# A change to a kernel

A Trainium2 kernel in raw Bass. Each change is traced through the code before it is run; then its result is given, and at the end why.

## The inputs

From the reference program:

~~~python
kernel_name = 'mk_xattn_ffn_d4_seqx_r8_f45ad8'
~~~

The reference program's inputs, by name, type and shape:

~~~text
x: float32 [4, 256, 128]
ctx_1024: float32 [4, 256, 128]
_lenS2: int32 [4]
mask_BxS2_bf1: bool [4, 256]
mask_1x1xSxS2_if1: int32 [1, 1, 256, 256]
L0_xattn_W_q: float32 [128, 128]
L0_xattn_W_k: float32 [128, 128]
L0_xattn_W_v: float32 [128, 128]
L0_xattn_W_o: float32 [128, 128]
L0_ffn_shared_w1: float32 [512, 128]
L0_ffn_shared_b1: float32 [512]
L0_ffn_shared_w2: float32 [128, 512]
L0_ffn_shared_b2: float32 [128]
L0_ffn_router_w: float32 [8, 128]
L0_ffn_router_b: float32 [8]
L0_ffn_spec_w1: float32 [8, 512, 128]
L0_ffn_spec_b1: float32 [8, 512]
L0_ffn_spec_w2: float32 [8, 128, 512]
L0_ffn_spec_b2: float32 [8, 128]
L1_xattn_wq: float32 [128, 128, 8]
L1_xattn_wk: float32 [128, 128, 8]
L1_xattn_wv: float32 [128, 128, 8]
L1_xattn_bu: float32 [128, 8]
L1_xattn_bv: float32 [128, 8]
L1_xattn_wo: float32 [128, 8, 128]
L1_xattn_pos_w: float32 [128, 128]
L1_ffn_g1: float32 [128]
L1_ffn_be1: float32 [128]
L1_ffn_mix_w: float32 [128, 128]
L1_ffn_mix_b: float32 [128]
L1_ffn_g2: float32 [128]
L1_ffn_be2: float32 [128]
L1_ffn_router_w: float32 [128, 8]
L1_ffn_w1: float32 [8, 128, 512]
L1_ffn_b1: float32 [8, 512]
L1_ffn_w2: float32 [8, 512, 128]
L1_ffn_b2: float32 [8, 128]
L2_xattn_w_q: float32 [128, 128]
L2_xattn_w_k: float32 [128, 128]
L2_xattn_w_v: float32 [128, 128]
L2_xattn_w_o: float32 [128, 128]
L2_ffn_Wr: float32 [128, 8]
L2_ffn_W1: float32 [8, 128, 512]
L2_ffn_W2: float32 [8, 512, 128]
L3_xattn_Wq: float32 [128, 128]
L3_xattn_bq: float32 [128]
L3_xattn_Wk: float32 [128, 128]
L3_xattn_bk: float32 [128]
L3_xattn_Wv: float32 [128, 128]
L3_xattn_bv: float32 [128]
L3_xattn_Wo: float32 [128, 128]
L3_xattn_bo: float32 [128]
L3_ffn_wr: float32 [128, 8]
L3_ffn_br: float32 [8]
L3_ffn_w1: float32 [8, 128, 512]
L3_ffn_b1: float32 [8, 512]
L3_ffn_w2: float32 [8, 512, 128]
L3_ffn_b2: float32 [8, 128]
~~~

## The kernel

This version passes the check below. Parts that the changes do not touch are left out, as marked.

~~~python
import concourse.bass as bass
from concourse import mybir
from contextlib import ExitStack
B, S, D = 4, 256, 128
TOK = B * S
NT = TOK // 128
F, E = 512, 8
FC = F // 128
H1 = 8
BH1 = B * H1
POS = 128
PAIR = H1 // 2
UNITS = NT * PAIR
BAND = 3 * POS - 1
LEFT = POS // 2 - 1
FILLED = (LEFT + POS, LEFT + 2 * POS)
LN_EPS = 1e-5
BIG_NEG = -float(2 ** 30)
L0_NEG = -float(2 ** 32)
L1_NEG = -3.0e38
NARROW = {"a0": (8, 16, 0.25), "a2": (16, 8, float(8 ** -0.5)), "a3": (16, 8, 1.0)}
LAYER_OF = {"a0": 0, "a2": 1, "a3": 2}
# ... lines 23 to 28 stand in the diff
CAP = TOK
MORE = TOK // 128 - 1
BLOCKS = E + MORE
ROWW = 2 * D + 1
GROUPS = E + 1
WEXT = FC + D
NOWHERE = 1 << 20
def build(nc, A, out):
    fp32, bf16, i32, u8 = mybir.dt.float32, mybir.dt.bfloat16, mybir.dt.int32, mybir.dt.uint8
    fp32r = mybir.dt.float32r
    ALU, ACT, AX = mybir.AluOpType, mybir.ActivationFunctionType, mybir.AxisListType
    ctx = ExitStack()
    with ctx:
        def sb(name, shape, dt=fp32):
            return ctx.enter_context(nc.sbuf_tensor(name, shape, dt))
        made = {}
        def sem(name):
            if name not in made:
                made[name] = ctx.enter_context(nc.semaphore(name.replace(".", "_")))
            return made[name]
        narrow = {k: B * h for k, (h, _, _) in NARROW.items()}
        COUNTS = {n: [("a0", c("a0")), ("a2", c("a2")), ("a3", c("a3"))] for n, c in {
            **dict.fromkeys(("k", "kt", "v", "va", "q", "qt", "qp"), lambda k: 2), "kp": lambda k: 1,
            **dict.fromkeys(("S", "nm", "e", "ST", "pv"), lambda k: narrow[k]),
            **dict.fromkeys(("nmp", "nt", "nte", "oe", "ot", "att"), lambda k: narrow[k] // 4),
            **dict.fromkeys(("nq0", "nq1"), lambda k: 2 * narrow[k] if k != "a0" else 0),
            **dict.fromkeys(("attT", "ate", "out"), lambda k: B)}.items()}
        COUNTS |= {n: [(k, 2) for k in FFN] for n in ("lg", "lgc")}
        COUNTS |= {n: [(k, c(k)) for k in DENSE] for n, c in {
            "comb": lambda k: 2, **dict.fromkeys(("d", "ex"), lambda k: 2 * int(FFN[k][1] == 2)),
            **dict.fromkeys(("up", "h"), lambda k: 2 * FC * FFN[k][0]), **dict.fromkeys(("down", "acc", "wp"), lambda k: 2 * FFN[k][0]), "np": lambda k: 2,
            **dict.fromkeys(("cT", "cTe", "b2", "b2a"), lambda k: 0 if k == "f2" else 2)}.items()}
        halves = lambda keys: [f"{k}.{hf}" for k in keys for hf in range(2)]
        inner = lambda keys: [f"{k}.{hf}" for hf in range(2) for k in keys]
        norms = halves(("a0", "f0", "a1")) + inner(("f1", "f1b", "f1c")) + halves(("a2", "f2", "a3", "f3"))
        COUNTS |= {"mv": [(k, 1) for k in norms], "rstd": [(k, 1) for k in norms], "xn": [(k, 4) for k in norms]}
        turns = halves(("ctx", "a0", "f0", "a1")) + inner(("f1", "f1n")) + halves(("a2", "f2", "a3", "f3"))
        COUNTS |= {n: [(k, 1) for k in turns] for n in ("tr", "nT")}
        COUNTS["x"] = [("a0", B), ("a1", NT), ("a2", B), ("a3", B)]
# ... lines 68 to 74 left out
        def at(key, name, v):
            base = 0
            for k, total in COUNTS[name]:
                if k == key:
                    assert 0 < v <= total, (key, name, v)
                    return sem(name), base + v
                base += total
            raise KeyError(key)
        def mask_on_vector(key, i):
            return key == "a2" and i % 2 == 1
        def maxima_in_rows(key, g):
            return at(key, "nte", g + 1) if key == "a0" else at(key, f"nq{g % 2}", 16 * (g // 2 + 1))
# ... lines 87 to 105 left out
        half = sb("half", [128, NT])
        stats = sb("stats", [128, NT, 6])
        mv = sb("mv", [128, NT, 2])
        rstd = sb("rstd", [128, NT])
# ... lines 110 to 179 left out
        before, every = (xmw[:, 64 * i:64 * (i + 1)].bitcast(bf16) for i in range(2))
# ... lines 181 to 208 left out
        ORDER = ["a0", "f0", "a1", "f1", "a2", "f2", "a3", "f3"]
        NEXT = {"f1": "a2", "f2": "a3"}
        KV_STEP = {"f1": 8, "f2": 5}
        def bias_step(key, hf):
            return 5 if (key, hf) == ("f1", 0) else 3
        AFTER = dict(zip(ORDER, ORDER[1:]))
        BEFORE = dict(zip(ORDER[1:], ORDER))
        SLOTLOAD = {"f0": 1, "f1": 2, "f2": 3, "f3": 4}
        def x_ready(eng, key, hf=1):
# ... lines 218 to 220 left out
            elif ORDER[n - 1] in FFN:
                eng.wait_ge(*at(ORDER[n - 1], "acc", (hf + 1) * FFN[ORDER[n - 1]][0]))
# ... lines 223 to 227 left out
        def _(sp):
# ... lines 229 to 232 left out
            def expert(key, e):
                prev = {"f1": "f0", "f2": "f1", "f3": "f2"}.get(key)
                if prev and e < FFN[prev][0]:
                    sp.wait_ge(*at(prev, "down", FFN[prev][0] + e + 1))
                if key == "f3":
                    sp.dma_start(W[:, e, :], A["f3.wx"][e, :, 0:2 * F]).then_inc(sem(f"w.slot{e}"), 16)
                    return
                sp.dma_start(W[:, e, 0:F], A[f"{key}.w1"][e]).then_inc(sem(f"w.slot{e}"), 16)
                sp.dma_start(W[:, e, F:2 * F].rearrange("p (c d) -> p c d", c=FC),
                             A[f"{key}.w2"][e].rearrange("(c p) d -> p c d", p=128)).then_inc(sem(f"w.slot{e}"), 16)
# ... lines 243 to 255 left out
            def stack_out(key, side, half=None):
                cols = slice(0, TOK) if half is None else slice(512 * half, 512 * (half + 1))
                if side:
                    sp.wait_ge(*at(key, "kp", 1))
                    if key == "a3":
                        sp.wait_ge(*at("a2", "ST", narrow["a2"]))
                    elif key == "a2":
                        sp.wait_ge(sem("c.zero"), 1)
                else:
                    sp.wait_ge(*at(key, "qp", half + 1))
                sp.dma_start(scratch[side, :, :, cols], parts[:, :, cols]).then_inc(sem("st.w"), 16)
            def stack_in(key, side, half=None):
                H, d, _ = NARROW[key]
                cols = slice(0, TOK) if half is None else slice(512 * half, 512 * (half + 1))
                dst = (Qs, Ks)[side]
                sp.wait_ge(sem("st.w"), 16 * (3 * LAYER_OF[key] + (1 if side else 2 + half)))
                src = scratch[side].rearrange("(h i) c t -> i h c t", i=d)
                for r, pair in enumerate(PAIRS):
                    sp.dma_start(dst[r * d:(r + 1) * d, 0:H, cols], src[:, :, pair[side], cols])\
                      .then_inc(sem("st.k" if side else f"st.q{half}"), 16)
            def stack(key, side, half=None):
                stack_out(key, side, half)
                stack_in(key, side, half)
# ... lines 279 to 285 left out
            def maxima_to_rows(key, g):
                b, h = divmod(4 * g, NARROW[key][0])
                sp.wait_ge(*at(key, "nte", g + 1))
                sp.dma_start(Qs[MAX_ROW:MAX_ROW + 12, h:h + 4, S * b:S * (b + 1)], nmT[g % 2][0:12, :].unsqueeze(1).broadcast_to([12, 4, S]))\
                  .then_inc(sem(f"nq{g % 2}"), 16)
            stack("a0", 1)
# ... lines 292 to 294 left out
            stack("a0", 0, 0)
            stack("a0", 0, 1)
            for e in range(9):
                expert("f0", e)
# ... lines 299 to 303 left out
            sp.wait_ge(*at("a0", "pv", narrow["a0"]))
# ... lines 305 to 316 left out
                    sp.wait_ge(*ahead_done(("CVO", 0)))
                    sp.wait_ge(*ahead_done(("CVO", 1)))
                else:
                    sp.wait_ge(sem("a1.nm"), 2 * PAIR * (t - 1))
                skew = bass.AP(bands.tensor, t * 128 * H1 * BAND + POS - 1, [[H1 * BAND - 1, 128], [BAND, H1], [1, S]])
                sp.dma_start(posk[t % 2], skew).then_inc(sem(f"a1.pos{t % 2}"), 16)
            for e in range(6):
                expert("f1", e)
            band_out(0)
            expert("f1", 6)
            band_out(1)
            band_in(0)
            expert("f1", 7)
            band_in(1)
            for t in range(2, NT):
                band_out(t)
                band_in(t)
            sp.wait_ge(sem("c.zrow"), 1)
            sp.dma_start(sent.rearrange("(p r) c -> p r c", p=128),
                         zrow[:, :].unsqueeze(1).broadcast_to([128, (E + 1) * CAP // 128, ROWW])).then_inc(sem("ld.zrow"), 16)
            for key, nxt in (("a2", "f2"), ("a3", "f3")):
                stack(key, 1)
                if key == "a2":
                    own_in()
# ... lines 341 to 356 stand in the diff
            for e in range(E):
                sp.dma_start(got[e], sent[CAP * e:CAP * e + 128, :]).then_inc(sem(f"f3.got{e}"), 16)
            sp.wait_ge(sem("f3.plan"), 1)
            for j in range(MORE):
                r0 = sp.value_load(plan[0:1, j:j + 1], min_val=0, max_val=GROUPS * CAP - 128)
                sp.dma_start(got[E + j], sent[bass.ds(r0, 128), :]).then_inc(sem(f"f3.got{E + j}"), 16)
            for j in range(MORE):
                e0 = sp.value_load(plan[0:1, MORE + j:MORE + j + 1], min_val=0, max_val=E - 1)
                sp.dma_start(wmore[j], A["f3.wx"].rearrange("e p c -> p e c")[:, bass.ds(e0, 1), :].rearrange("p e c -> p (e c)"))\
                  .then_inc(sem(f"f3.w{j}"), 16)
            for i in range(3):
                sp.wait_ge(sem(f"stored{i}"), 16 * len(range(i, BLOCKS, 3)))
        @block.gpsimd
        def _(pool):
            chain = [0]
            def link(ins):
                chain[0] += 1
                ins.then_inc(sem("pool.chain"), 1)
                pool.wait_ge(sem("pool.chain"), chain[0])
            def own_rows(rows_):
                link(pool.memset(rows_, 0.0))
                for c in range(3):
                    link(pool.affine_select(out=rows_, in_=rows_, compare_op=ALU.not_equal, fill=1.0, base=-4 * c,
                                            pattern=[[-1, 4], [0, 128]], channel_multiplier=1))
            link(pool.memset(ident[:, :], 0.0))
            link(pool.affine_select(out=ident[:, :], in_=ident[:, :], compare_op=ALU.not_equal, fill=1.0, base=0,
                                    pattern=[[-1, 128]], channel_multiplier=1))
            pool.tensor_copy(identb[:, :], ident[:, :]).then_inc(sem("c.ident"), 1)
            pool.wait_ge(sem("c.ident"), 1)
            link(pool.memset(half[:, :], -0.5))
            pool.iota(keyrow[:, :], pattern=[[1, S]], base=0, channel_multiplier=0, allow_small_or_imprecise_dtypes=True)\
                .then_inc(sem("c.keyrow"), 1)
            pool.wait_ge(sem("c.keyrow"), 1)
            link(pool.iota(qpos[:, :].rearrange("p (b t) -> p b t", t=2), pattern=[[0, B], [128, 2]], base=0,
                           channel_multiplier=1, allow_small_or_imprecise_dtypes=True))
            own_rows(own[:, :, :])
            for t in nmT:
                link(pool.memset(t[:, :], 0.0))
            link(pool.memset(lowert[:, :, :], 1.0))
            pool.affine_select(out=lowert[:, :, :], in_=lowert[:, :, :], compare_op=ALU.is_gt, fill=0.0, base=0,
                               pattern=[[1, E], [-1, E]], channel_multiplier=0).then_inc(sem("c.rest"), 1)
            pool.wait_ge(sem("c.rest"), 1)
            link(pool.memset(comb[:, :, :], 1.0))
            link(pool.memset(zrow[:, 0:2 * D], 0.0))
            pool.memset(zrow[:, 2 * D:ROWW].bitcast(i32), NOWHERE).then_inc(sem("c.zrow"), 1)
            pool.wait_ge(sem("c.zrow"), 1)
            pool.memset(Va[:, :, :, :], 0.0).then_inc(sem("c.Va"), 1)
# ... lines 404 to 419 stand in the diff
                                        pattern=[[1, 128]], channel_multiplier=-1))
                flat = dict(base=0, channel_multiplier=0, allow_small_or_imprecise_dtypes=True)
                link(pool.iota(fullw, pattern=[[0, E], [128, MORE]], **{**flat, "base": 128}))
                link(pool.iota(ebase, pattern=[[CAP, E]], **flat))
                link(pool.iota(jrow, pattern=[[128, MORE], [CAP, GROUPS]], **{**flat, "base": 128}))
                link(pool.iota(jblk, pattern=[[1, MORE], [0, GROUPS]], **flat))
                link(pool.iota(jexp, pattern=[[0, MORE], [1, GROUPS]], **flat))
                link(pool.memset(jexp[:, :, E:GROUPS], 0.0))
                pool.memset(more[:, E:GROUPS], 99.0).then_inc(sem("f3.tables"), 1)
            def send_rows(hf):
                pool.wait_ge(sem("f3.idx"), hf + 1)
                pool.wait_ge(sem("f3.xc"), hf + 1)
                pool.wait_ge(sem("f3.ids"), 1)
                pool.wait_ge(sem("ld.zrow"), 16)
                for t in range(4 * hf, 4 * hf + 4):
                    pool.indirect_dma_start(sent, bass.IndirectOffsetOnAxis(idx[:, t:t + 1], 0), sends[hf][:, t - 4 * hf, :], None)\
                        .then_inc(sem("f3.sent"), 16)
            def wide_tables():
                pool.wait_ge(*at("a0", "ST", narrow["a0"]))
                pool.wait_ge(*at("a0", "attT", B))
                link(pool.memset(bstx, 0.0))
                link(pool.memset(selh, 0.0))
                for i in range(4):
# ... lines 443 to 445 left out
                        link(ins)
                ins.then_inc(sem("c.sel"), 1)
            def maxima_parts(key, groups):
                for g in groups:
                    pool.wait_ge(*at(key, "nm", 4 * g + 4))
                    if g >= 2:
                        pool.wait_ge(*at(key, "nt", g - 1))
                    f = negmax[:, g % 2]
                    p = nmp[:, g % 2].rearrange("p t (c h) -> p t c h", c=3)
                    link(pool.tensor_copy(p[:, :, 0, :], f))
                    link(pool.tensor_tensor(f, f, p[:, :, 0, :], ALU.subtract))
                    link(pool.tensor_copy(p[:, :, 1, :], f))
                    pool.tensor_tensor(p[:, :, 2, :], f, p[:, :, 1, :], ALU.subtract).then_inc(sem("nmp"), 1)
            def widen(t):
                pool.wait_ge(sem("a1.r"), 2 * (t + 1))
                r = band(t)
                main = r[:, :, LEFT:LEFT + POS]
                if t % 2:
                    pool.tensor_copy(r[:, :, LEFT + POS:], main)
                    ins = pool.tensor_copy(r[:, :, 0:LEFT], main[:, :, 0:1].broadcast_to([128, H1, LEFT]))
                else:
                    ins = pool.tensor_copy(r[:, :, 0:LEFT], main[:, :, POS - LEFT:])
                ins.then_inc(sem("a1.band"), 1)
            for name in norms:
                if name == "a1.0":
                    wide_tables()
                layer_norm_rstd(name)
                for t in {"a1.0": (0, 1), "a1.1": (2, 3, 4, 5, 6), "f1.0": (7,)}.get(name, ()):
                    widen(t)
                if name == "a0.0":
                    pool.memset(Qs[96:128, 0:8, :], 1.0).then_inc(sem("c.rows"), 1)
                    pool.wait_ge(sem("c.rows"), 1)
                if name == "f1c.1":
                    pool.wait_ge(sem("a1.pv"), UNITS)
                    own_rows(own2)
                    link(pool.memset(Va[:, :, :, :], 0.0))
                    pool.memset(big[:, 0:16384], 0.0).then_inc(sem("c.zero"), 1)
# ... lines 483 to 494 stand in the diff
                pool.wait_ge(sem("f3.y"), j + 1)
                pool.indirect_dma_start(out, bass.IndirectOffsetOnAxis(got[j][:, 2 * D:ROWW].bitcast(i32), 0), yB[j % 3], None,
                                        bounds_check=TOK - 1, oob_is_err=False).then_inc(sem(f"stored{j % 3}"), 16)
        @block.vector
        def _(dve):
            chain = [0]
            v = nc.vector
            def link(ins):
                chain[0] += 1
                ins.then_inc(sem("dve.chain"), 1)
                dve.wait_ge(sem("dve.chain"), chain[0])
            def norm_stats(key, hf, src):
                n = norms.index(f"{key}.{hf}")
                if n:
                    dve.wait_ge(*at(norms[n - 1], "xn", 4))
                for t in range(4 * hf, 4 * hf + 4):
                    ins = v.bn_stats(stats[:, t, :], src[:, t, :])
                link(ins)
                for t in range(4 * hf, 4 * hf + 4):
                    ins = v.bn_aggr(mv[:, t, :], stats[:, t, :])
                ins.then_inc(sem("mv"), 1)
            def norm_apply(key, hf, src, dst):
                dve.wait_ge(*at(f"{key}.{hf}", "rstd", 1))
                for t in range(4 * hf, 4 * hf + 4):
                    v.tensor_scalar(dst[:, t if dst is not sends[hf] else t - 4 * hf, 0:D], src[:, t, :], mv[:, t, 0:1], rstd[:, t:t + 1],
# ... lines 520 to 555 left out
            def values(key):
                H, d, _ = NARROW[key]
                dve.wait_ge(*((sem("c.Va"), 1) if key == "a0" else (sem("c.zero"), 1)))
                Vk = Va[:, :, 0:H, :]
                v.memset(Vk[:, :, :, d:d + 1], 1.0)
                for c in range(2):
# ... lines 562 to 564 left out
                    for t in range(4):
                        if key == "a3":
                            ins = v.tensor_tensor(dst[:, t], src[:, t], rows[:, 5, :].rearrange("p (h w) -> p h w", w=d), ALU.add)
# ... lines 568 to 570 left out
            def attention(key):
# ... lines 572 to 574 left out
                if key == "a0":
# ... lines 576 to 582 left out
                    masks()
                ffn_key = AFTER[key]
                L = LAG[key]
                def normalise(g):
                    b, j = g // G, g % G
                    src = bank[PVB[g % 2]][:, 256:512].rearrange("p (t h w) -> p t h w", t=2, w=32)
                    dve.wait_ge(*at(key, "ot", g + 1))
                    if g:
                        dve.wait_ge(*at(key, "att", g))
                    link(v.reciprocal(rc[:, :, :], src[:, :, :, d]))
                    if key == "a0":
                        link(v.tensor_tensor(rc[:, :, :], rc[:, :, :],
                                             qmask[:, 2 * b:2 * b + 2].unsqueeze(2).broadcast_to([128, 2, 4]), ALU.mult))
                    for t in range(2):
                        if t == 0 and b >= 2 and j == 0:
                            dve.wait_ge(*at(key, "attT", b - 1))
                        ins = v.tensor_tensor(att[b % 2][:, t, 4 * d * j:4 * d * (j + 1)].rearrange("p (h w) -> p h w", w=d),
                                              src[:, t, :, 0:d], rc[:, t, :].unsqueeze(2).broadcast_to([128, 4, d]), ALU.mult)
                    ins.then_inc(sem("att"), 1)
                def residual(b):
                    dve.wait_ge(*at(key, "out", b + 1))
                    xs = x[:, 2 * b:2 * b + 2, :]
                    ins = v.tensor_tensor(xs, xs, bank[M[0]][:, 0:256].rearrange("p (t d) -> p t d", t=2), ALU.add)
                    if key == "a3":
# ... lines 607 to 612 stand in the diff
                        dve.wait_ge(*at(key, "S", i + 1))
                        if j == 0 and g >= 2:
                            dve.wait_ge(*at(key, "nmp", g - 1))
                        if mask_on_vector(key, i):
                            if i >= 4:
                                dve.wait_ge(*at(key, "nm", i - 3))
                            for t in range(2):
                                ins = v.tensor_tensor_reduce(unused[i % 4 // 2 * 2 + t], bank[i % 2][:, 256 * t:256 * (t + 1)], madd2[:, t, :], -1.0, -L1_NEG,
                                                             ALU.add, ALU.min, negmax[:, g % 2, t, j:j + 1])
                        else:
                            ins = v.tensor_reduce(negmax[:, g % 2, :, j], bank[i % 2][:, :].rearrange("p (t k) -> p t k", t=2),
                                                  AX.X, ALU.max, negate=True)
                        ins.then_inc(sem("nm"), 1)
                    g, j = divmod(i - L - 9, 4)
                    if j == 0 and 0 <= g < n // 4:
                        normalise(g)
# ... lines 629 to 640 stand in the diff
                    if i == 2 * H + L + 11:
                        x_ready(dve, ffn_key, 0)
                        norm_stats(ffn_key, 0, x)
                    if i == 2 * H + L + 12:
                        norm_apply(ffn_key, 0, x, xn if ffn_key in DENSE else sends[0])
                    if i == 2 * H + L + 16 and ffn_key in DENSE:
                        split_input(ffn_key, 0)
                    if i == (n + L + 14 if ffn_key in DENSE else 2 * H + L + 18):
                        router(ffn_key, 0)
                    if i == 2 * H + L + 21 and ffn_key not in DENSE:
                        rows_of(0)
            def split_input(key, hf):
                cols = slice(512 * hf, 512 * (hf + 1))
                dve.wait_ge(*at(f"{'f1n' if key == 'f1' else key}.{hf}", "nT", 1))
                link(v.tensor_copy(nH[:, cols], nT[1][:, cols]))
                v.tensor_tensor(nL[:, cols], nT[1][:, cols], nH[:, cols].bitcast(fp32), ALU.subtract).then_inc(sem("np"), 1)
            def split_weights(key, u):
                e = u % FFN[key][0]
                if u >= 2:
                    dve.wait_ge(*at(key, "up", FC * (u - 1)))
                elif key != "f1":
                    before = ORDER[ORDER.index(key) - 1]
                    dve.wait_ge(*at(before, "pv", narrow[before]))
                dve.wait_ge(sem(f"w.slot{e}"), 32 * SLOTLOAD[key] if e < 8 else 32)
                link(v.tensor_copy(wH[u % 2][:, :], W[:, e, 0:F]))
                v.tensor_tensor(wL[u % 2][:, :], W[:, e, 0:F], wH[u % 2][:, :].bitcast(fp32), ALU.subtract).then_inc(sem("wp"), 1)
            def router(key, hf):
                nE, keep = FFN[key]
                ts = slice(4 * hf, 4 * hf + 4)
                n = [4, E]
                lgh, exh, selh, combh = lg[:, ts, :], ex[:, ts, :], sel[:, ts, :], comb[:, ts, 0:E]
                tmaxh, tsumh = tmax[:, ts], tsum[:, ts]
                ca, cb = cmp_a[:, ts], cmp_b[:, ts]
                dve.wait_ge(*at(key, "lg", hf + 1))
                src = bank[bank_of(f"{key}.{hf}", 0)][:, 0:4 * E].rearrange("p (t e) -> p t e", e=E)
                if key in ("f0", "f3"):
                    r = int(key == "f3")
                    v.tensor_tensor(lgh, src, rb[:, r:r + 1, :].broadcast_to([128, 4, E]), ALU.add).then_inc(sem("lgc"), 1)
# ... lines 679 to 689 left out
                link(v.tensor_tensor(ca, ca, cb, ALU.add))
                link(v.tensor_reduce(selh, ca, AX.X, ALU.add))
                if keep == 1:
                    v.tensor_scalar(oneh[:, ts, :], selh, float(keep), None, ALU.is_lt).then_inc(sem("f3.sel"), 1)
# ... lines 694 to 696 left out
                if key == "f1":
                    link(v.tensor_reduce(tsumh, exh, AX.X, ALU.add))
                link(v.tensor_tensor(selh, selh, exh, ALU.mult))
                if key != "f1":
                    link(v.tensor_reduce(tsumh, selh, AX.X, ALU.add))
                link(v.reciprocal(tsumh, tsumh))
                v.tensor_tensor(combh, selh, tsumh.unsqueeze(2).broadcast_to([128, 4, E]), ALU.mult).then_inc(sem("comb"), 1)
            def rows_of(hf):
                ts = slice(4 * hf, 4 * hf + 4)
                dve.wait_ge(sem("f3.cum"), hf + 1)
                dve.wait_ge(sem("f3.tables"), 1)
                link(v.tensor_tensor(slot, bank[M[0]][:, 0:4 * E].rearrange("p (t e) -> p t e", e=E),
                                     ebase.unsqueeze(1).broadcast_to([128, 4, E]), ALU.add))
                link(v.tensor_tensor(slot, slot, oneh[:, ts, :], ALU.mult))
                with nc.allow_low_precision(reason="whole numbers below 2^24"):
                    v.tensor_reduce(idx[:, ts], slot, AX.X, ALU.add).then_inc(sem("f3.idx"), 1)
            def plan_blocks():
# ... lines 714 to 716 left out
                link(v.tensor_reduce(more[:, 0:E], w56, AX.X, ALU.add))
                link(v.tensor_tensor(pre[:, 0:E, :], more[:, 0:E].unsqueeze(1).broadcast_to([128, E, E]), lowert[:, :, :], ALU.mult))
                link(v.tensor_copy(pre[:, E, :], more[:, 0:E]))
                link(v.tensor_reduce(first, pre, AX.X, ALU.add))
                link(v.tensor_tensor(last9, first, more, ALU.add))
# ... lines 722 to 724 left out
                link(v.scalar_tensor_tensor(rowv, first.unsqueeze(1).broadcast_to(grid), -128.0, jrow, ALU.mult, ALU.add))
                link(v.tensor_tensor(rowv, rowv, inlo, ALU.mult))
                link(v.tensor_tensor(inhi, inlo, jexp, ALU.mult))
                with nc.allow_low_precision(reason="whole numbers below 2^24"):
                    link(v.tensor_reduce(plan[:, 0:MORE], rowv, AX.X, ALU.add))
                    v.tensor_reduce(plan[:, MORE:2 * MORE], inhi, AX.X, ALU.add).then_inc(sem("f3.plan"), 1)
            def routed():
# ... lines 732 to 742 left out
                def finished(j):
# ... lines 744 to 747 left out
                    link(v.tensor_tensor(yB[j % 3], bank[4 + j % 2][:, 0:128], b2r, ALU.add))
                    v.tensor_tensor(yB[j % 3], yB[j % 3], got[j][:, D:2 * D], ALU.add).then_inc(sem("f3.y"), 1)
# ... lines 750 to 790 left out
            def position_scores(t):
                for c in range(2):
# ... lines 793 to 797 left out
                    v.tensor_tensor(band(t)[:, 4 * c:4 * c + 4, LEFT:LEFT + POS],
                                    bank[M[c]][:, :].rearrange("p (h r) -> p h r", h=4),
                                    brow[:, 512 * c:512 * (c + 1)].rearrange("p (h r) -> p h r", h=4), ALU.add).then_inc(sem("a1.r"), 1)
            def ffn(key):
                nE, keep = FFN[key]
                nxt = AFTER.get(key)
# ... lines 804 to 808 left out
                for u in range(2 * nE):
# ... lines 810 to 824 left out
                    if u:
                        dve.wait_ge(*at(key, "acc", u))
                    if e == bias_step(key, hf) + 2 and key != "f2":
                        dve.wait_ge(*at(key, "b2a", hf + 1))
                    for i in range(4):
                        t = 4 * hf + i
                        ins = v.scalar_tensor_tensor(x[:, t, :], bank[4 + u % 2][:, 128 * i:128 * (i + 1)], comb[:, t, e:e + 1],
                                                     x[:, t, :], ALU.mult, ALU.add)
                    ins.then_inc(sem("acc"), 1)
                    if key == "f0" and u >= 1 and 2 * u - 1 < len(AHEAD):
                        evacuate_ahead(2 * u - 1)
                    if e == bias_step(key, hf) + 1 and key != "f2":
                        dve.wait_ge(*at(key, "acc", u + 1))
                        dve.wait_ge(*at(key, "b2", hf + 1))
                        xs = x[:, 4 * hf:4 * hf + 4, :]
                        v.tensor_tensor(xs, xs, bank[M[1]][:, :].rearrange("p (t d) -> p t d", t=4), ALU.add)\
# ... lines 841 to 852 left out
                    if u == nE and nxt:
                        x_ready(dve, nxt, 0)
                        norm_stats(nxt, 0, x)
                    if u == nE + 1 and nxt:
                        norm_apply(nxt, 0, x, xn)
                    if u == nE + 4 and nxt in NARROW:
                        query_parts(nxt, 0)
            def wide_attention():
# ... lines 861 to 863 left out
                def negated(i):
# ... lines 865 to 870 left out
                    for j in range(2):
                        k = 2 * (i % 8) + j
                        v.tensor_tensor_reduce(negS[2 * (i % 2) + j], bank[i % 2][:, 256 * j:256 * (j + 1)], posk[t % 2][:, 2 * p + j, :],
                                               -1.0, -L1_NEG, ALU.add, ALU.min, r1[:, k:k + 1]).then_inc(sem("a1.nm"), 1)
# ... lines 875 to 878 left out
                def add_heads(i):
                    t, p = divmod(i, PAIR)
                    dve.wait_ge(sem("a1.pv"), i + 1)
                    for j in range(2):
                        k = 2 * (i % 8) + j
                        ins = v.scalar_tensor_tensor(x[:, t, :], bank[4 + i % 2][:, 128 * j:128 * (j + 1)], r2[:, k:k + 1], x[:, t, :],
                                                     ALU.mult, ALU.add)
                        if j == 0:
                            link(ins)
                    ins.then_inc(sem("a1.acc"), 1)
                    dve.wait_ge(sem("a1.acc"), i + 1)
# ... lines 890 to 902 left out
            def inner_layer(hf, stage):
                ts = slice(4 * hf, 4 * hf + 4)
# ... lines 905 to 911 left out
                elif stage == 2:
                    norm_apply("f1b", hf, xn, xm)
                    dve.wait_ge(*at(f"f1b.{hf}", "xn", 4))
                    link(v.tensor_tensor(xm[:, ts, :], xm[:, ts, :], row(0, 4), ALU.mult))
                    v.tensor_tensor(xm[:, ts, :], xm[:, ts, :], row(1, 4), ALU.add).then_inc(sem("f1.n"), 1)
                    dve.wait_ge(sem("f1.n"), hf + 1)
                    link(v.tensor_tensor(xn[:, ts, :], xn[:, ts, :], xm[:, ts, :], ALU.add))
                    link(v.tensor_tensor(xn[:, ts, :], xn[:, ts, :], row(2, 4), ALU.add))
                elif stage == 3:
                    dve.wait_ge(sem("f1.mix"), hf + 1)
                    v.tensor_tensor(xm[:, ts, :], xn[:, ts, :], bank[bank_of(f"f1.{hf}", 1)][:, :].rearrange("p (t d) -> p t d", t=4), ALU.add)\
# ... lines 923 to 925 left out
                    link(v.tensor_tensor(x[:, ts, :], x[:, ts, :], xm[:, ts, :], ALU.add))
                elif stage == 4:
                    norm_apply("f1c", hf, xm, xn)
                    dve.wait_ge(*at(f"f1c.{hf}", "xn", 4))
                    link(v.tensor_tensor(xn[:, ts, :], xn[:, ts, :], row(3, 4), ALU.mult))
                    v.tensor_tensor(xn[:, ts, :], xn[:, ts, :], row(4, 4), ALU.add).then_inc(sem("f1.n2"), 1)
# ... lines 932 to 941 left out
        def _(act):
            a = nc.scalar
            def load_table(key, func):
                i = ORDER.index(key)
                act.wait_ge(sem("c.rest"), 1)
                a.activation(warm[:, i:i + 1], half[:, 0:1], func)
# ... lines 948 to 950 left out
            def queries(key, hf):
# ... lines 952 to 954 left out
                if key == "a3":
# ... lines 956 to 964 left out
            def keep_x(hf):
                x_ready(act, "f3", hf)
                act.wait_ge(*at("f2", "down", 16))
                ts = slice(4 * hf, 4 * hf + 4)
                a.activation(sends[hf][:, :, D:2 * D], x[:, ts, :], ACT.Copy).then_inc(sem("f3.xc"), 1)
# ... lines 970 to 985 left out
            def project(key):
                for c in range(2):
                    act.wait_ge(*at(key, "k", c + 1))
                    kt = KT[:, 512 * c:512 * (c + 1)]
                    if key == "a3":
# ... lines 991 to 994 left out
            def attention(key):
                H, d, scale = NARROW[key]
                n = B * H
                if key == "a0":
# ... lines 999 to 1004 left out
                def maxima_turned(g):
                    act.wait_ge(*at(key, "nt", g + 1))
                    if g >= 2:
                        act.wait_ge(*(at(key, "ST", 4 * g - 4) if key == "a0" else maxima_in_rows(key, g - 2)))
                    a.activation(nmT[g % 2][0:12, :], bank[7][0:12, 0:256], ACT.Copy).then_inc(sem("nte"), 1)
                for i in range(n + L + 15):
                    if i >= 6 and (i - 6) % 4 == 0 and (i - 6) // 4 < n // 4:
                        maxima_turned((i - 6) // 4)
                    j = i - L
                    if 0 <= j < n:
                        act.wait_ge(*at(key, "ST", j + 1))
                        if j >= NPT:
                            act.wait_ge(*at(key, "pv", j - NPT + 1))
                        a.activation(PTs[j % NPT][:, :, :], bank[2 + j % 2][:, :].rearrange("p (c q) -> p c q", c=2), ACT.Exp)\
                            .then_inc(sem("e"), 1)
                    g, j = divmod(i - L - 6, 4)
                    if j == 0 and 0 <= g < n // 4:
                        act.wait_ge(*at(key, "pv", 4 * g + 4))
                        if g >= 2:
                            act.wait_ge(*at(key, "ot", g - 1))
                        a.activation(Os[g % 2][:, :], bank[PVB[g % 2]][:, 0:256], ACT.Copy).then_inc(sem("oe"), 1)
                    b, j = divmod(i - L - 8, H)
                    if j == 0 and 1 <= b <= B:
                        act.wait_ge(*at(key, "attT", b))
# ... lines 1029 to 1035 stand in the diff
                        act.wait_ge(sem("c.masksT"), 1)
                        a.activation(maddT[:, :, :], bank[7][:, :].rearrange("p (c q) -> p c q", c=2), ACT.Copy).then_inc(sem("c.maddT"), 1)
                    if i == 2 * H + L + 15:
                        copy_T(ffn_key, 0, nT[1])
                        if ffn_key not in DENSE:
                            keep_x(0)
            def evacuate_ahead(i):
                name = AHEAD[i]
                act.wait_ge(sem("a1.pa"), i // 2 + 1)
                src, part = bank[M[0]][:, :], slice(512 * name[-1], 512 * (name[-1] + 1))
                scale = float(D) ** -0.5
                if name[0] == "bst":
                    act.wait_ge(sem("c.sel"), 1)
                    for j in range(3):
                        ins = a.activation(bstx[:, 32 * j:32 * j + H1], src[:, 0:H1], ACT.Copy, scale=scale)
                elif name[0] == "AT":
                    ins = a.activation(AT[:, part], src, ACT.Copy)
                elif name[0] == "AR":
                    ins = a.activation(AR[:, part], src, ACT.Copy, scale=scale)
                elif name[0] == "bv":
                    act.wait_ge(*at("f0", "comb", 2))
                    ins = a.activation(brow[:, part], src, ACT.Copy, scale=scale)
                elif name[0] == "gT":
                    ins = a.activation(gf[:, part], src, ACT.Copy)
# ... lines 1060 to 1068 left out
            def ffn(key, nTk):
                nE, keep = FFN[key]
                bi = {"f0": 0, "f1": 1, "f3": 2}.get(key)
                func = {"f0": ACT.Gelu_apprx_tanh, "f1": ACT.Silu, "f2": ACT.Relu, "f3": ACT.Gelu}[key]
                act.wait_ge(sem("ld.small"), SMALL)
                load_table(key, func)
                nxt = AFTER.get(key)
                for u in range(2 * nE):
# ... lines 1077 to 1100 left out
                    if e == bias_step(key, hf) + 1 and key != "f2":
# ... lines 1102 to 1106 left out
                    if u == nE + 3 and nxt:
                        copy_T(nxt, 0, nT[0])
                    if u == nE + 4 and nxt in NARROW:
                        queries(nxt, 0)
            def wide_attention():
# ... lines 1112 to 1116 left out
                def probabilities(i):
                    if i >= 2:
                        act.wait_ge(sem("a1.T"), i - 1)
                    if i >= 8:
                        act.wait_ge(sem("a1.acc"), i - 7)
# ... lines 1122 to 1156 left out
        def _(pe):
# ... lines 1158 to 1223 left out
            def attention(key):
# ... lines 1225 to 1229 left out
                if key == "a0":
# ... lines 1231 to 1236 left out
                if key == "a0":
# ... lines 1238 to 1240 left out
                else:
                    pe.wait_ge(sem("c.masks"), 1)
                    pe.wait_ge(sem("ld.own"), 16 * 16)
                    if key == "a3":
                        pe.wait_ge(sem("ld.nomax"), 16)
                def scores(i):
# ... lines 1247 to 1249 left out
                    mask = key == "a2" and not mask_on_vector(key, i)
# ... lines 1251 to 1275 left out
                def shifted(i):
# ... lines 1277 to 1279 left out
                    if key == "a2" and i == 0:
                        pe.wait_ge(sem("c.maddT"), 1)
                    dst = take(2 + i % 2)
                    for c in range(2):
                        o = dst[:, 256 * c:256 * (c + 1)]
                        ins = mm(o, Ks[:, h, S * b + 128 * c:S * b + 128 * (c + 1)], Qs[:, h, S * b:S * (b + 1)],
                                 start=True, stop=key == "a3")
                        if key == "a0":
                            ins = mm(o, own[:, i % 4, :], nmT[i // 4 % 2][:, :], start=False, stop=True)
                        if key == "a2":
# ... lines 1290 to 1316 left out
                    reader[M[0]] = at(key, "ate", b + 1)
                def out_project(b):
                    pe.wait_ge(*at(key, "ate", b + 1))
                    dst = take(M[0])
                    for t in range(2):
                        ins = mm(dst[:, 128 * t:128 * (t + 1)], attT[b % 2][:, 128 * t:128 * (t + 1)], aw[:, w + 3, :], start=True, stop=True)
                    ins.then_inc(sem("out"), 1)
                    reader[M[0]] = at(key, "x", b + 1)
                for i in range(n + L + 15):
                    if i < n:
                        scores(i)
                    if i >= 6 and (i - 6) % 4 == 0 and (i - 6) // 4 < n // 4:
                        turn_maxima((i - 6) // 4)
                    if L <= i < n + L:
                        shifted(i - L)
                    g, j = divmod(i - L - 5, 4)
                    if j == 0 and 0 <= g < n // 4:
                        probs_v(g)
                    g, j = divmod(i - L - 8, 4)
                    if j == 0 and 0 <= g < n // 4:
                        token_major(g)
                    b, j = divmod(i - L - 7, H)
                    if j == 0 and 1 <= b <= B:
                        out_transpose(b - 1)
# ... lines 1341 to 1347 stand in the diff
                        turn_mask()
                    if i == n + L + 7 and ffn_key in DENSE:
                        up(ffn_key, 0)
                    if i == 2 * H + L + 14:
                        turn_norm(ffn_key, 0)
                    if i == (n + L + 14 if ffn_key in DENSE else 2 * H + L + 17):
                        logits(ffn_key, 0)
                    if i == 2 * H + L + 20 and ffn_key not in DENSE:
                        ranks(0)
            def ranks(hf):
                pe.wait_ge(sem("f3.sel"), hf + 1)
                pe.wait_ge(sem("f3.tables"), 1)
                dst = take(M[0])
                cum = dst[:, 0:4 * E].rearrange("p (t e) -> p t e", e=E)
                ins = mm(dst[:, 0:4 * E], before, oneh[:, 4 * hf:4 * hf + 4, :], start=True, stop=False, skip_group_check=True)
                for t in range(4 * hf + 3):
                    to = max(t + 1 - 4 * hf, 0)
                    ins = mm(cum[:, to:4, :], every, oneh[:, t:t + 1, :].broadcast_to([128, 4 - to, E]), start=False,
                             stop=t == 4 * hf + 2, skip_group_check=True)
                if hf:
                    for t in range(NT):
                        ins = mm(dst[:, 64:64 + E], every, oneh[:, t, :], start=t == 0, stop=t == NT - 1, skip_group_check=True)
                ins.then_inc(sem("f3.cum"), 1)
                reader[M[0]] = (sem("f3.idx"), hf + 1) if hf == 0 else (sem("f3.plan"), 1)
# ... lines 1372 to 1449 left out
            def ffn(key, nTk):
                nE, keep = FFN[key]
                nxt = AFTER.get(key)
                def down(u):
# ... lines 1454 to 1463 left out
                    reader[4 + u % 2] = at(key, "acc", u + 1)
# ... lines 1465 to 1481 left out
                for u in range(2 * nE):
# ... lines 1483 to 1496 left out
                    if e == bias_step(key, hf) and key != "f2":
                        weights_turned(hf)
                    if e == bias_step(key, hf) + 1 and key != "f2":
# ... lines 1500 to 1506 left out
                    if u == nE + 2 and nxt:
                        turn_norm(nxt, 0)
                    if u == nE + 3 and nxt in NARROW:
                        queries(nxt, 0)
            def inner_layer(hf, stage):
                if stage == 0:
                    turn("f1", hf, xm, lambda t: (sem("f1.n"), hf + 1))
# ... lines 1514 to 1524 left out
            def wide_attention():
# ... lines 1526 to 1550 left out
                def heads_out(i):
# ... lines 1552 to 1567 left out
                    reader[4 + i % 2] = (sem("a1.acc"), i + 1)
# ... lines 1569 to 1597 left out
def kernel(**inputs):
# ... lines 1599 to 1607 left out
    a = {
# ... lines 1609 to 1627 left out
        "f2.w1": g["L2_ffn_W1"], "f2.w2": g["L2_ffn_W2"],
# ... lines 1629 to 1642 left out
~~~

## The check

Each version is built for the chip and then run in the instruction-level simulator with its race detector on. The run must end, and the outputs must be finite and agree with the reference within bounds. A version can fail by a data race, a semaphore race, a deadlock, NaN or inf, wrong values, a read of memory that it has not written, or a refusal by the build. The simulator fills memory that was never written with NaN and refuses most reads of bytes that still belong to an earlier tile. The race detector takes semaphore waits and drains, with what follows from them, as order. Queue order serves between TensorE's matmuls and transposes, except in the row-tile case below; on another engine it does not order a compute instruction's write after an earlier compute instruction's read, whatever the distance. It also counts as data races, when nothing orders them, two engines on one PSUM bank and 32-partition quadrant, reads included; two matmuls from different row tiles of one tiling mode into one bank and quadrant; and two Pool instructions in which different Q7 cores both read or both write the same 16 partitions, the cores being counted from each operand's start partition. A wait on an engine's compute instruction covers its earlier compute instructions. Most reads of SBUF or PSUM bytes last written under another tensor's name are refused, padding included.

## Change 1, to the kernel above

~~~diff
--- before.py
+++ after.py
@@ -23,6 +23,7 @@
 PAIRS = ((0, 0), (0, 1), (1, 0), (1, 1), (0, 2), (2, 0))
 MASK_ROW = 96
 MAX_ROW = 48
+SECOND_HALF = {"a0": 1, "a2": 12, "a3": 12}
 LAG = {"a0": 8, "a2": 11, "a3": 11}
 FFN = {"f0": (9, 2), "f1": (8, 2), "f2": (8, 2), "f3": (8, 1)}
 DENSE = ("f0", "f1", "f2")
@@ -341,16 +342,14 @@
                 else:
                     no_maxima()
                 stack(key, 0, 0)
-                maxima_to_rows(key, 0)
-                stack_out(key, 0, 1)
-                maxima_to_rows(key, 1)
-                stack_in(key, 0, 1)
-                for g in range(2, 16):
+                for g in range(16):
+                    if g == 4:
+                        stack_out(key, 0, 1)
                     maxima_to_rows(key, g)
-                    if g >= 4 and g % 2 == 0:
-                        expert(nxt, g // 2 - 2)
-                for e in range(6, 8):
-                    expert(nxt, e)
+                    if g == 4:
+                        stack_in(key, 0, 1)
+                    if g >= 6:
+                        expert(nxt, g - 6) if g < 14 else None
             sp.wait_ge(*at("a3", "ST", narrow["a3"]))
             sp.dma_start(wext[:, :, :], A["f3.wx"][:, :, 2 * F:].rearrange("e p c -> p e c")).then_inc(sem("f3.wext"), 16)
             sp.wait_ge(sem("f3.sent"), 16 * NT)
@@ -404,16 +403,17 @@
             def layer_norm_rstd(name):
                 ts = slice(4 * int(name[-1]), 4 * int(name[-1]) + 4)
                 pool.wait_ge(*at(name, "mv", 1))
-                link(pool.tensor_scalar(rstd[:, ts], mv[:, ts, 1], LN_EPS, None, ALU.add))
-                pool.tensor_tensor(rstd[:, ts], rstd[:, ts], half[:, ts], ALU.pow).then_inc(sem("rstd"), 1)
+                pool.tensor_scalar(rstd[:, ts], mv[:, ts, 1], LN_EPS, -0.5, ALU.add, ALU.pow).then_inc(sem("rstd"), 1)
                 pool.wait_ge(*at(name, "rstd", 1))
-            def route_tables():
+            def row_numbers():
                 pool.wait_ge(*at("f2", "down", 16))
                 pool.wait_ge(*at("f1", "acc", 16))
                 pool.wait_ge(sem("st.w"), 16 * 9)
                 for hf in range(2):
                     ins = pool.iota(sends[hf][:, :, 2 * D:ROWW].bitcast(i32), pattern=[[128, 4], [0, 1]], base=512 * hf, channel_multiplier=1)
                 ins.then_inc(sem("f3.ids"), 1)
+            def route_tables():
+                pool.wait_ge(*at("f1", "acc", 16))
                 link(pool.memset(every, 1.0))
                 link(pool.memset(before, 1.0))
                 link(pool.affine_select(out=before, in_=before, compare_op=ALU.is_gt, fill=0.0, base=0,
@@ -483,12 +483,14 @@
                     pool.wait_ge(sem("c.zero"), 1)
                 if name in ("a0.1", "a2.1", "a3.1"):
                     maxima_parts(name[:2], range(0, 8 if name == "a0.1" else 2))
-                if name == "a3.1":
+                if name == "f2.1":
                     route_tables()
                 if name in ("a2.1", "a3.1"):
                     maxima_parts(name[:2], range(2, 13))
                 if name in ("f2.0", "f3.0"):
                     maxima_parts(BEFORE[name[:2]], range(13, 16))
+                if name == "f3.0":
+                    row_numbers()
                 if name in ("f3.0", "f3.1"):
                     send_rows(int(name[-1]))
             for j in range(BLOCKS):
@@ -607,6 +609,7 @@
                         link(ins)
                         ins = v.tensor_tensor(xs, xs, row(6, 2), ALU.add)
                     ins.then_inc(sem("x"), 1)
+                start = SECOND_HALF[key]
                 for i in range(n + L + 15):
                     if i < n:
                         g, j = divmod(i, 4)
@@ -629,12 +632,12 @@
                     b, j = divmod(i - L - 10, H)
                     if j == 0 and 1 <= b <= B:
                         residual(b - 1)
-                    if i == 1:
+                    if i == start:
                         x_ready(dve, key, 1)
                         norm_stats(key, 1, x)
-                    if i == 2:
+                    if i == start + 1:
                         norm_apply(key, 1, x, xn)
-                    if i == 7:
+                    if i == start + 6:
                         query_parts(key, 1)
                     if i in (n + L + 4, n + L + 6) and ffn_key in DENSE:
                         split_weights(ffn_key, (i - n - L - 4) // 2)
@@ -1029,7 +1032,7 @@
                         if b >= 3:
                             act.wait_ge(*at(key, "out", b - 2))
                         a.activation(attT[(b - 1) % 2][:, :], bank[6][:, 0:256], ACT.Copy).then_inc(sem("ate"), 1)
-                    if i == 4:
+                    if i == SECOND_HALF[key] + 3:
                         copy_T(key, 1, nT[0])
                         queries(key, 1)
                     if key == "a2" and i == 2:
@@ -1341,7 +1344,7 @@
                     b, j = divmod(i - L - 9, H)
                     if j == 0 and 1 <= b <= B:
                         out_project(b - 1)
-                    if i == 4:
+                    if i == SECOND_HALF[key] + 3:
                         turn_norm(key, 1)
                         queries(key, 1)
                     if key == "a2" and i == 2:
~~~

### Trace

1. The hunks in order.
- Constants: adds `SECOND_HALF = {"a0": 1, "a2": 12, "a3": 12}`.
- SP queue, a2 and a3: all sixteen `maxima_to_rows` are in one loop. `stack_out(key, 0, 1)` and `stack_in(key, 0, 1)` move to g == 4, and experts 0 to 7 go to g = 6 to 13 (`scratch`, `Qs`, `W`, `st.w`, `st.q1`, `nq0`, `nq1`).
- Pool `layer_norm_rstd`: an add and a pow become one `tensor_scalar` on `rstd`. The `f3.ids` iotas split off as `row_numbers`.
- Pool norm loop: `route_tables()` moves from "a3.1" to "f2.1", and `row_numbers()` runs at "f3.0".
- Vector attention: `start = SECOND_HALF[key]`. The second half's `norm_stats`, `norm_apply` and `query_parts` move from trips 1, 2 and 7 to start, start + 1 and start + 6.
- Scalar and TensorE attention: `copy_T`, `turn_norm` and `queries` for half 1 move from trip 4 to start + 3.

2. Trip numbers. `NARROW` gives a0 eight heads, so n = 32, and a2 and a3 sixteen heads, so n = 64. For a0, start = 1 yields trips 1, 2, 7 and 4, exactly the old ones, so a0 is unaltered. For a2 and a3 the vector work is now at trips 12, 13 and 18, and the Scalar and TensorE work at 15. Half 1 covers batches 2 and 3. Its first score unit is 2 * 16 = 32, so consuming it that late is plausible by itself.

3. The one-instruction rstd: `pool.tensor_scalar(rstd[:, ts], mv[:, ts, 1], LN_EPS, -0.5, ALU.add, ALU.pow)`. Operands are SBUF tiles of four columns per partition and two immediates, so Pool touches no PSUM. It computes (var + eps)^(-0.5), the same as the pair did. Does losing the `link` disturb a count? `chain[0]` grows only inside `link`, so its waits stay consistent. The bytes are written after `pool.wait_ge(*at(name, "mv", 1))`, and the vector read comes after `at(..., "rstd", 1)`. `rstd` still gets one increment per name. `half` keeps its memset and is still read by `load_table`. Nothing fails here.

4. Who releases Pool into the a2 maxima? In `norms`, "a2.0" and then "a2.1" follow the f1 group. For both of these names the Pool loop does `layer_norm_rstd(name)` first. For "a2.1" that begins with `pool.wait_ge(*at("a2.1", "mv", 1))`. Only afterwards does `if name in ("a0.1", "a2.1", "a3.1")` run `maxima_parts("a2", range(0, 2))`. For "a2.0" no maxima are made. The diff leaves this order untouched. So the first a2 increment of `nmp` lies behind the mv of "a2.1".

5. Who raises that mv? `ins.then_inc(sem("mv"), 1)` in `norm_stats`, one per norm name. `at` sums the totals in the order of `norms`, so "a2.1" needs its own increment after a2.0's. In `norm_stats` the vector first waits for the preceding norm's `xn`, so the order is fixed. The call for a2 half 1 is `if i == start:`, which is now trip 12.

6. Run the vector loop of a2 by hand. Trips 0 to 3: g = 0; each waits for S and writes `negmax[:, 0, ...]`, and `nm` rises by one. Trips 4 to 7: g = 1, into `negmax[:, 1, ...]`; the condition g >= 2 is false. Trip 8: g, j = 2, 0, and the printed lines say `if j == 0 and g >= 2: dve.wait_ge(*at(key, "nmp", g - 1))`, that is `at("a2", "nmp", 1)`. COUNTS gives `nmp` narrow // 4 per layer: a0 has 32 // 4 = 8 and a2 has 64 // 4 = 16. The value awaited is 8 + 1 = 9.

7. Can `nmp` reach 9 at that point? Its printed increment is the last line of `maxima_parts`. Layer a0 contributed range(0, 8), that is 8. The ninth is `maxima_parts("a2", ...)` with g = 0, whose own waits (`nm` 4) would be met by trip 3. Pool however stands in `layer_norm_rstd("a2.1")`, waiting for the mv of step 5. That mv comes at vector trip 12, and the vector stands at trip 8. Each waits for the other.

8. Is there any way around? The vector runs its stream in order, so trip 12 cannot overtake the wait in trip 8. Pool's `wait_ge` likewise stands ahead of `maxima_parts` in its program. Before the change, trip 1 gave mv well before trip 8, so Pool got through and the ninth `nmp` came. Could left-out vector lines call `norm_stats("a2", 1, ...)` earlier? For the next layer `ffn` and the visible tails call it for half 0 only, and the changed hunk holds the half-1 call. An extra call would also exceed the count of one per name. The cycle stays.

9. The other engines follow. TensorE stops once its S banks await the vector's `nm`, Scalar stops on later products, and SP waits on `nte`. None of them supplies mv or `nmp`.

10. The remaining places. SP's `stack_out` at g = 4 waits for `qp` 2, raised at vector trip 18, while `maxima_to_rows(g = 3)` needs `nte` from Scalar trip 18; these are of a similar age, and SP gives no second cycle before the one above. The expert loop gives g - 6 = 0 to 7, each once. `st.w` counts per layer keep the order side 1, half 0, half 1. `route_tables` at "f2.1" no longer waits for `st.w` 16 * 9 or `f2` down 16. Whether its tables lie on bytes still in use is decided by left-out allocations, and it comes after the a2 stop in any case. `row_numbers` keeps all three old waits and comes before `send_rows(0)`, which needs `f3.ids`.

11. Weighing. No printed line shows a race or an illegal operand earlier in the run, since a0 is unaltered and the rstd change closes through `mv` and `rstd`. The cycle between the vector's `nmp` wait at a2 trip 8 and Pool's mv wait for "a2.1" holds on every schedule. The forecast is that execution will stop in layer a2.

Verdict before the run: it deadlocks (chance of passing: 3 in 100).

### Result

The version was refused by the build.

~~~text
AssertionError: tensor_scalar on nc.gpsimd: op0=add and op1=pow must each be one of bypass, add, subtract, mult, max, min, is_equal, is_gt, is_ge, is_le, is_lt, the Pool engine's TENSOR_SCALAR op set (neuron-cc: NCC_IXCG966 "Instruction engine check failed (Pool)"; a bit-vector op pair is a Vector-engine-only form there, NCC_IBIR766). not_equal and the bit-vector ops run on nc.vector.tensor_scalar; divide, pow, mod and abs_max on neither engine's tensor_scalar
  line 1643, in kernel: build(nc, handles, o)
  line 368, in build: @block.gpsimd
  line 472, in _: layer_norm_rstd(name)
  line 406, in layer_norm_rstd: pool.tensor_scalar(rstd[:, ts], mv[:, ts, 1], LN_EPS, -0.5, ALU.add, ALU.pow).then_inc(sem("rstd"), 1)
~~~

## Trying a fix

The message refuses `op1=pow` in the `tensor_scalar` of `layer_norm_rstd`, reached from line 472 at line 406: Pool's set for that instruction lacks pow, and Vector's form lacks it too. Change 1 set this off by folding an add and a `tensor_tensor` pow together. The accepted pair must return, with its `link` ordering the write of `rstd` before the read.

Steps 4 to 8 also found a deadlock that the refusal hides. Pool waits for the mv of "a2.1" at vector trip 12, while the vector needs `nmp` 1 at trip 8 and `nmp` 2 at trip 12, ahead of that mv. Groups 0 and 1 need only `nm` 4 and 8, so Pool can make them after "a2.0"; likewise "a3.0". That keeps the late second half, which lowering `SECOND_HALF` would undo.

~~~diff
--- before.py
+++ after.py
@@ -404,5 +404,6 @@
                 ts = slice(4 * int(name[-1]), 4 * int(name[-1]) + 4)
                 pool.wait_ge(*at(name, "mv", 1))
-                pool.tensor_scalar(rstd[:, ts], mv[:, ts, 1], LN_EPS, -0.5, ALU.add, ALU.pow).then_inc(sem("rstd"), 1)
+                link(pool.tensor_scalar(rstd[:, ts], mv[:, ts, 1], LN_EPS, None, ALU.add))
+                pool.tensor_tensor(rstd[:, ts], rstd[:, ts], half[:, ts], ALU.pow).then_inc(sem("rstd"), 1)
                 pool.wait_ge(*at(name, "rstd", 1))
             def row_numbers():
@@ -482,5 +483,5 @@
                     pool.memset(big[:, 0:16384], 0.0).then_inc(sem("c.zero"), 1)
                     pool.wait_ge(sem("c.zero"), 1)
-                if name in ("a0.1", "a2.1", "a3.1"):
+                if name in ("a0.1", "a2.0", "a3.0"):
                     maxima_parts(name[:2], range(0, 8 if name == "a0.1" else 2))
                 if name == "f2.1":
~~~

The pair passed before, so the build should accept it. With groups 0 and 1 made early, the vector passes trips 8 and 12 and raises the mv of "a2.1"; Pool then makes group 2 before trip 16 needs it. Counts of `nmp`, `mv` and `rstd` are unchanged. Left-out lines carry the risk: PSUM banks taken by the queries at trip 15, `NPT`, and the bytes under the tables that `route_tables` now writes at "f2.1". A pass is somewhat likelier than not. Chance of passing: 57 in 100.

The patched version passed the check.

The run confirms the two edits together; neither was tested alone, and the patched version was not run on a chip. The build accepts the restored pair, and the a2 and a3 maxima get through with the second half still at trip 12. Both faults are cured without added order beyond need. Given up is the one-instruction rstd. Keeping the old trips for a2 and a3, a `SECOND_HALF` of 1, in place of the new names would also break the cycle, at the cost of the later start.

## Why change 1 failed

The deciding rule comes from the message: both ops of a Pool `tensor_scalar` must come from a listed set. The assertion is raised while `build` traces the Pool body, already for the first name in `norms`, "a0.0". Before the change, `tensor_scalar` carried add alone, and the power went through a `tensor_tensor` with `half`, a different instruction that the passing build accepts.

The second fault's rule is that each engine's waits block all that follows in its own program. Before the change, the mv of the second half came at trip 1, ahead of the first `nmp` wait, so Pool's order did no harm.

On a chip. The build refuses this version, so no program exists and nothing reaches a chip.

The trace in hindsight. Step 3 went wrong. It checked memory space, immediates, chain counts and the `mv` and `rstd` waits, but took the op pair as legal on Pool, closing with "Nothing fails here". Step 11's "No printed line shows a race or an illegal operand" repeats that. The removed lines were a hint: they kept pow out of `tensor_scalar` and spent a `half` operand on a `tensor_tensor` instead.

Steps 4 to 8 argue a second fault, and the printed lines bear it out, though no run showed it by itself. Where the engines would come to rest is less sure than steps 7 and 9 say. If `turn_maxima(0)`, in left-out lines, waits for `nmp` at TensorE trip 6, TensorE stops there and the vector stops at trip 7 for want of `S`; mv still lies behind that, so the deadlock remains. The patched version does not have it: `maxima_parts` for groups 0 and 1 now follows the rstd of "a2.0" or "a3.0", so the waits at trips 8 and 12 are met. The build refusal comes first, so step 11's forecast of a stop in layer a2 and the verdict "it deadlocks" name the wrong failure: nothing was executed.

To carry over. When a change gives a Pool `tensor_scalar` a new op, as by folding two instructions into one, check each op against the set that Pool's `tensor_scalar` accepts, before tracing semaphores; pow is outside it, though the passing code uses it in a Pool `tensor_tensor`.
